# A change to a kernel

A Trainium2 kernel in raw Bass. Each change is traced through the code before it is run; then its result is given, and at the end why.

## The inputs

From the reference program:

~~~python
kernel_name = 'mk_rec_standalone_d1_rec_r8_1de338'
_drawn_inputs = setup_inputs
def setup_inputs(seed: int=0):
    np.random.seed(seed)
    _w = jnp.asarray
    def _rec_inputs():
        import jax
        import jax.numpy as jnp
        _rk = jax.random.key(seed)
        r_hist_items = -0.000161372 + 0.999968 * jax.random.normal(jax.random.fold_in(_rk, 1), (2048, 200, 128), jnp.float32)
        r_hist_mask = jax.random.bernoulli(jax.random.fold_in(_rk, 2), 0.5013, (2048, 200))
        r_hist_age_hours = jax.random.uniform(jax.random.fold_in(_rk, 3), (2048, 200), jnp.float32, 0.0, 168)
        r_hist_popularity = jax.random.uniform(jax.random.fold_in(_rk, 4), (2048, 200), jnp.float32, 0.0, 0.999999)
        return (r_hist_items, r_hist_mask, r_hist_age_hours, r_hist_popularity)
    r_hist_items, r_hist_mask, r_hist_age_hours, r_hist_popularity = _rec_inputs()
    def _L0_rec_setup():
        import jax, jax.numpy as jnp
        import numpy as np
        B, T, D = (512, 200, 128)
        K_SHORT = 5
        key = jax.random.key(seed)
        ks = jax.random.split(key, 8)
        hist_items = jax.random.normal(ks[0], (B, T, D), dtype=jnp.float32)
        hist_mask = jax.random.randint(ks[1], (B, T), 0, 2).astype(bool)
        hist_mask = hist_mask.at[:, 0].set(True)
        hist_age_hours = jax.random.uniform(ks[2], (B, T), dtype=jnp.float32) * 168.0
        hist_popularity = jax.random.uniform(ks[3], (B, T), dtype=jnp.float32)
        s = 1.0 / float(np.sqrt(D))
        Wq = jax.random.normal(ks[4], (D, D), dtype=jnp.float32) * s
        Wk = jax.random.normal(ks[5], (D, D), dtype=jnp.float32) * s
        Wv = jax.random.normal(ks[6], (D, D), dtype=jnp.float32) * s
        gate_w = jax.random.normal(ks[7], (1, 2), dtype=jnp.float32) * 0.5
        gate_b = jnp.zeros((1,), dtype=jnp.float32)
        ln_gamma = jnp.ones((D,), dtype=jnp.float32)
        ln_beta = jnp.zeros((D,), dtype=jnp.float32)
        decay_alpha = jnp.asarray(0.05, dtype=jnp.float32)
        return {'hist_items': hist_items, 'hist_mask': hist_mask, 'hist_age_hours': hist_age_hours, 'hist_popularity': hist_popularity, 'Wq': Wq, 'Wk': Wk, 'Wv': Wv, 'gate_w': gate_w, 'gate_b': gate_b, 'ln_gamma': ln_gamma, 'ln_beta': ln_beta, 'decay_alpha': decay_alpha}
    _L0_rec_all = _L0_rec_setup()
    _L0_rec_in = {k: v for k, v in _L0_rec_all.items() if k in ('Wq', 'Wk', 'Wv', 'gate_w', 'gate_b', 'ln_gamma', 'ln_beta', 'decay_alpha')}
    del _L0_rec_all
    return {'r_hist_items': r_hist_items, 'r_hist_mask': r_hist_mask, 'r_hist_age_hours': r_hist_age_hours, 'r_hist_popularity': r_hist_popularity, 'L0_rec_Wq': _L0_rec_in['Wq'], 'L0_rec_Wk': _L0_rec_in['Wk'], 'L0_rec_Wv': _L0_rec_in['Wv'], 'L0_rec_gate_w': _L0_rec_in['gate_w'], 'L0_rec_gate_b': _L0_rec_in['gate_b'], 'L0_rec_ln_gamma': _L0_rec_in['ln_gamma'], 'L0_rec_ln_beta': _L0_rec_in['ln_beta'], 'L0_rec_decay_alpha': _L0_rec_in['decay_alpha']}
def setup_inputs(seed=0):
    import zlib
    import numpy as np
    out = dict(_drawn_inputs(seed))
    spreads = {'L0_rec_ln_gamma': (1.0, 0.2), 'L0_rec_ln_beta': (0.0, 0.1)}
    factors = {'r_hist_popularity': 64.0, 'L0_rec_gate_w': 8.0}
    for name, (base, spread) in spreads.items():
        noise = np.random.default_rng([zlib.crc32(name.encode()), seed]).standard_normal(out[name].shape)
        drawn = base * np.exp(spread * noise) if base else spread * noise
        out[name] = jnp.asarray(drawn.astype(out[name].dtype))
    for name, factor in factors.items():
        out[name] = (out[name] * factor).astype(out[name].dtype)
    return out
~~~

## The kernel

This version passes the check below. Parts that the changes do not touch are left out, as marked.

~~~python
from contextlib import ExitStack
import concourse.bass as bass
from concourse import mybir
F32 = mybir.dt.float32
BF16 = mybir.dt.bfloat16
I32 = mybir.dt.int32
U8 = mybir.dt.uint8
ALU = mybir.AluOpType
ACT = mybir.ActivationFunctionType
AX_X = mybir.AxisListType.X
P = 128
USERS_PER_CHUNK = 16
CHUNKS = 4
PAIR = 2
STRIP = P // CHUNKS
GROUP = USERS_PER_CHUNK * CHUNKS
BLOCKS = P // USERS_PER_CHUNK
WINDOW = 5
X_SLOTS = 3
UNROLL = 6
TILE_RING = UNROLL // 2
FIRST_LOOP, LOOPS = 5, 4
MASKED = -1.0e30
HALVES = 2
SV = 13
SV_HALF = (SV + 1) // 2
class Step:
    def __init__(self, const, it=None, stride=UNROLL):
        self.const, self.it, self.stride = const, it, stride
# ... lines 30 to 33 left out
    def per(self, n):
        return Step(self.const // n, self.it, self.stride // n)
    def times(self, factor, plus=0):
        if self.it is None:
            return factor * self.const + plus
        return self.it * (factor * self.stride) + (factor * self.const + plus)
    def inside(self, first, end):
        return self.it is not None or first <= self.const < end
def wait(eng, sem, value):
    if not isinstance(value, int) or value > 0:
        eng.wait_ge(sem, value)
def hold(eng, sem, value, held):
    wait(eng, sem, value)
    eng.sem_inc(held, 1)
def run_steps(eng, step, first, last):
    for i in range(first, FIRST_LOOP):
        step(Step(i))
    with eng.Fori(0, LOOPS) as it:
        for u in range(UNROLL):
            step(Step(FIRST_LOOP + u, it))
    for i in range(FIRST_LOOP + UNROLL * LOOPS, last + 1):
        step(Step(i))
def build(nc, items, mask, age, popularity, Wq, Wk, Wv, gate_w, gate_b, ln_gamma, ln_beta, decay_alpha, out):
    USERS, T, D = items.shape
    J = T // BLOCKS
    HALF = [0, (J + 1) // 2, J]
    GROUPS = USERS // GROUP
    TILES = USERS // P
    SP_ = J - SV
    SCALE = 1.0 / float(D) ** 0.5
# ... lines 64 to 71 left out
    with ctx:
        def sb(name, shape, dt=F32):
            return ctx.enter_context(nc.sbuf_tensor(name, shape, dt))
        def ps(name):
            return ctx.enter_context(nc.psum_tensor(name, [P, 512], F32))
        def sem(name):
            return ctx.enter_context(nc.semaphore(name))
# ... lines 79 to 81 left out
        attn_w = sb("attn_w", [P, CHUNKS, J, USERS_PER_CHUNK])
# ... lines 83 to 91 left out
        exp_sums = sb("exp_sums", [P, CHUNKS])
        sums_sb = sb("sums_sb", [P, D])
        mean_t = sb("mean_t", [P, PAIR * USERS_PER_CHUNK, BLOCKS])
        inv_den = sb("inv_den", [P, 1])
        attended = sb("attended", [P, D])
        attended_t = sb("attended_t", [P, P])
        age_n = sb("age_n", [P, T])
        pop_n = sb("pop_n", [P, T])
# ... lines 100 to 116 left out
        result = sb("result", [P, D])
        ident = sb("ident", [P, P])
        own = sb("own", [P, USERS_PER_CHUNK])
        pick = sb("pick", [P, CHUNKS, USERS_PER_CHUNK])
        pick2 = sb("pick2", [P, PAIR, USERS_PER_CHUNK])
        times_i = maskf[:, :].bitcast(I32)
        times = sb("times", [P, T])
        base_i = sb("base_i", [P, 1], I32)
# ... lines 125 to 136 left out
        attn_ps = ps("attn_ps")
        turn_ps = ps("turn_ps")
        max_ps = ps("max_ps")
        val_ps = ps("val_ps")
        mean_t_ps = turn_ps[:, 0:PAIR * USERS_PER_CHUNK]
        max_t_ps = max_ps[0:CHUNKS, 0:P]
        max_p_ps = max_ps[:, P:P + CHUNKS]
        attended_t_ps = val_ps[:, 0:P]
        long_ps = val_ps[:, P:P + D]
        x_loaded = [[sem(f"x_loaded{s}_{n}") for n in range(2 * HALVES)] for s in range(X_SLOTS)]
        x_free = sem("x_free")
        users_loaded = sem("users_loaded")
        consts_loaded = sem("consts_loaded")
        consts_built = sem("consts_built")
# ... lines 151 to 153 left out
        psum_cleared = sem("psum_cleared")
# ... lines 155 to 172 left out
        shifted = sem("shifted")
        exps_ready = sem("exps_ready")
        attn_w_ready = sem("attn_w_ready")
        exp_sums_ready = sem("exp_sums_ready")
        attn_sums_ready = sem("attn_sums_ready")
        inv_den_ready = sem("inv_den_ready")
        attended_ready = sem("attended_ready")
        attended_turned = sem("attended_turned")
# ... lines 181 to 193 left out
        row_idx_ready = sem("row_idx_ready")
# ... lines 195 to 200 left out
        row_base_moved = sem("row_base_moved")
        window_loaded = sem("window_loaded")
        short_sums = sem("short_sums")
# ... lines 204 to 208 left out
        held = {e: sem(f"held_{e}") for e in ("sync", "gpsimd", "vector")}
# ... lines 210 to 214 left out
        def _(sp):
            def load_users(k):
                hold(sp, ctx_sums, k.times(2), held["sync"])
                hold(sp, age_exp_ready, k.times(1), held["sync"])
                at = k.times(1)
                sp.dma_start(mask_n[:, :], mask_t[at]).then_inc(users_loaded, 16)
                sp.dma_start(age_n[:, :], age_t[at]).then_inc(users_loaded, 16)
                sp.dma_start(pop_n[:, :], pop_t[at]).then_inc(users_loaded, 16)
            def load_rows(g, h):
                for q in range(HALVES):
                    hold(sp, x_free, g.times(1, 1 - X_SLOTS), held["sync"])
                    sp.dma_start(x[g.const % X_SLOTS][:, PAIR * h:PAIR * (h + 1), HALF[q]:HALF[q + 1], :]
                                 .rearrange("p c j d -> p c (j d)"),
                                 items_g[g.times(1)][:, PAIR * h:PAIR * (h + 1), HALF[q] * D:HALF[q + 1] * D])\
                      .then_inc(x_loaded[g.const % X_SLOTS][HALVES * h + q], 16)
            def spread_logs(k):
                hold(sp, logs_summed, k.times(1, 1), held["sync"])
# ... lines 232 to 238 left out
            def step(i):
                if i.const % 2 == 0 and i.inside(-2, GROUPS - 2):
                    load_users((i + 2).per(2))
                if i.inside(0, GROUPS):
                    load_rows(i, 0)
                    load_rows(i, 1)
                if i.const % 2 == 0 and i.inside(-2, GROUPS - 2):
                    spread_logs((i + 2).per(2))
            run_steps(sp, step, -2, GROUPS - 1)
        @block.gpsimd
        def _(pool):
            nc.gpsimd.memset(ident[:, :], 0.0).then_inc(consts_built, 1)
            nc.gpsimd.memset(pick[:, :, :], 0.0).then_inc(consts_built, 1)
            nc.gpsimd.memset(own[:, :], 1.0).then_inc(consts_built, 1)
            nc.gpsimd.memset(ones8[:, :], 1.0).then_inc(consts_built, 1)
            nc.gpsimd.memset(tiny[:, 0:1], 1e-12).then_inc(consts_built, 1)
            nc.gpsimd.memset(tiny[:, 1:2], 1e-5).then_inc(consts_built, 1)
            nc.gpsimd.iota(times_i, [[1, T]], base=0, channel_multiplier=0).then_inc(consts_built, 1)
            nc.gpsimd.iota(base_i[:, :], [[0, 1]], base=0, channel_multiplier=T).then_inc(consts_built, 1)
            nc.gpsimd.memset(pick2[:, :, :], 0.0).then_inc(consts_built, 1)
            pool.wait_ge(consts_built, 9)
            nc.gpsimd.affine_select(out=ident[:, :], in_=ident[:, :], compare_op=ALU.not_equal, fill=1.0, base=0,
                                    pattern=[[-1, P]], channel_multiplier=1).then_inc(consts_built, 1)
            nc.gpsimd.affine_select(out=pick[:, :, :], in_=pick[:, :, :], compare_op=ALU.not_equal, fill=1.0, base=0,
                                    pattern=[[-STRIP, CHUNKS], [-1, USERS_PER_CHUNK]], channel_multiplier=1)\
                .then_inc(consts_built, 1)
            nc.gpsimd.affine_select(out=own[:, :], in_=own[:, :], compare_op=ALU.is_ge, fill=0.0, base=0,
                                    pattern=[[-BLOCKS, USERS_PER_CHUNK]], channel_multiplier=1).then_inc(consts_built, 1)
            nc.gpsimd.affine_select(out=pick2[:, :, :], in_=pick2[:, :, :], compare_op=ALU.not_equal, fill=1.0, base=0,
                                    pattern=[[-2 * STRIP, PAIR], [-1, USERS_PER_CHUNK]], channel_multiplier=1)\
                .then_inc(consts_built, 1)
            pool.wait_ge(consts_built, 13)
            nc.gpsimd.affine_select(out=pick2[:, :, :], in_=pick2[:, :, :], compare_op=ALU.not_equal, fill=1.0,
                                    base=-STRIP, pattern=[[-2 * STRIP, PAIR], [-1, USERS_PER_CHUNK]],
                                    channel_multiplier=1).then_inc(consts_built, 1)
            nc.gpsimd.affine_select(out=own[:, :], in_=own[:, :], compare_op=ALU.is_ge, fill=0.0, base=BLOCKS - 1,
                                    pattern=[[BLOCKS, USERS_PER_CHUNK]], channel_multiplier=-1)\
                .then_inc(consts_built, 1)
            pool.wait_ge(weights_ps, 2)
            def multiply(g, c):
                wait(pool, query_copied, g.times(2, c // PAIR + 1))
                wait(pool, scored_a, g.times(CHUNKS, c + 1 - 2))
                nc.gpsimd.tensor_tensor(products[c % 2][:, :, :], x[g.const % X_SLOTS][:, c, SV:J, :],
                                        query_sb[c // PAIR][:, c % PAIR:c % PAIR + 1, :].to_broadcast([P, SP_, D]), ALU.mult)\
                    .then_inc(products_ready, 1)
# ... lines 284 to 293 left out
            def sum_logs(k):
                wait(pool, log_ready, k.times(1, 1))
                wait(pool, penalty_ready, k.times(1, 1))
                nc.gpsimd.tensor_tensor(logs_n[:, :, 0:J], decay[:, :].rearrange("p (t j) -> p t j", t=BLOCKS),
                                        logs_n[:, :, 0:J], ALU.add)\
                    .then_inc(logs_summed, 1)
            def fetch_windows(k):
                wait(pool, row_idx_ready, k.times(1, 1))
                hold(pool, short_sums, k.times(WINDOW + 1), held["gpsimd"])
                for w in range(WINDOW):
                    nc.gpsimd.indirect_dma_start(
                        out=window[:, w, :], out_offset=None, in_=rows[:, :],
                        in_offset=bass.IndirectOffsetOnAxis(ap=row_idx[k.const % TILE_RING][:, 0:1], axis=0),
                        element_offset=w * D).then_inc(window_loaded, 16)
            def step(i):
                odd = i.const % 2 == 1
                if (i - 1).inside(0, GROUPS):
                    multiply(i - 1, 2)
                if not odd and i.inside(-2, GROUPS - 2):
                    sum_logs((i + 2).per(2))
                if (i - 1).inside(0, GROUPS):
                    multiply(i - 1, 3)
                if odd and i.inside(3, GROUPS + 3):
                    fetch_windows((i - 3).per(2))
                if i.inside(0, GROUPS):
                    multiply(i, 0)
                    multiply(i, 1)
                if odd and i.inside(-3, GROUPS - 3):
                    mask_decay((i + 3).per(2))
            run_steps(pool, step, -3, GROUPS + 2)
        @block.scalar
        def _(act):
            nc.scalar.preload_act_table_set("natural_log_exp_and_others")
# ... lines 327 to 334 left out
            act.wait_ge(alpha_v, 2)
            nc.scalar.activation(alpha[:, 3:4], alpha[:, 2:3], ACT.Exp, scale=-1.0).then_inc(alpha_a, 1)
            act.wait_ge(alpha_a, 1)
            nc.scalar.activation(alpha[:, 4:5], alpha[:, 3:4], ACT.Ln, bias=1.0).then_inc(alpha_a, 1)
            act.wait_ge(alpha_v, 5)
            act.wait_ge(consts_built, 9)
            def exp_age(k):
                wait(act, users_loaded, k.times(48, 48))
                wait(act, logs_summed, k.times(1))
                nc.scalar.activation(decay[:, :], age_n[:, :], ACT.Exp, scale=alpha[:, 7:8]).then_inc(age_exp_ready, 1)
            def log_decay(k):
                wait(act, decay_ready, k.times(1, 1))
                nc.scalar.activation(decay[:, :], decay[:, :], ACT.Ln, bias=tiny[:, 0:1]).then_inc(log_ready, 1)
            def exp_gate(k):
                wait(act, gate_chain, k.times(5, 5))
                nc.scalar.activation(ez, abs_z, ACT.Exp, scale=-1.0).then_inc(gate_exp, 1)
            def sum_products(g, c, first, end):
                if first == 0:
                    wait(act, products_ready, g.times(CHUNKS, c + 1))
                for j in range(first, end):
                    ins = nc.scalar.activation(products[c % 2][:, j, :], products[c % 2][:, j, :], ACT.Copy,
                                               accum_out=raw[g.const % 2][:, c, SV + j:SV + j + 1])
                if end == SP_:
                    ins.then_inc(scored_a, 1)
            def exponentials(g):
                wait(act, shifted, g.times(1, 1))
                wait(act, exp_sums_ready, g.times(1))
                wait(act, attn_w_ready, g.times(1))
                nc.scalar.activation(exps[:, :, :], logits[:, :, :], ACT.Exp).then_inc(exps_ready, 1)
            def copy_attended(g):
                wait(act, inv_den_ready, g.times(1, 1))
                wait(act, attended_turned, g.times(1))
                nc.scalar.activation(attended[:, :], attn_ps[:, 0:D], ACT.Copy, scale=inv_den[:, 0:1])\
                    .then_inc(attended_ready, 1)
            def copy_attended_t(k):
                wait(act, attended_turned, k.times(2, 2))
                wait(act, long_ready, k.times(1))
                nc.scalar.activation(attended_t[:, :], attended_t_ps, ACT.Copy).then_inc(attended_copied, 1)
            def copy_sums(g, h):
                wait(act, sums_ready, g.times(2, h + 1))
                wait(act, mean_turned, g.times(2, h))
                nc.scalar.activation(sums_sb[:, :], sums_ps[h][:, 0:D], ACT.Copy).then_inc(sums_copied, 1)
            def copy_mean(g, h):
                wait(act, mean_turned, g.times(2, h + 1))
                wait(act, query_ready, g.times(2, h))
                nc.scalar.activation(mean_t[:, :, :], mean_t_ps.rearrange("p (b t) -> p b t", t=1)
                                     .to_broadcast([P, PAIR * USERS_PER_CHUNK, BLOCKS]), ACT.Copy)\
                    .then_inc(mean_copied, 1)
            def copy_query(g, h):
                wait(act, products_ready, g.times(CHUNKS, PAIR * (h + 1) - CHUNKS))
                wait(act, query_ready, g.times(2, h + 1))
                nc.scalar.activation(query_sb[h][:, :, :].rearrange("p c d -> p (c d)"), query_ps[h][:, 0:PAIR * D],
                                     ACT.Copy).then_inc(query_copied, 1)
            def inverse_deviation(k):
                wait(act, stats_ready, k.times(2, 2))
                nc.scalar.activation(ln_var, mean_var1, ACT.Ln, bias=tiny[:, 1:2]).then_inc(ln_var_ready, 1)
                wait(act, ln_var_ready, k.times(1, 1))
                nc.scalar.activation(rstd, ln_var, ACT.Exp, scale=-0.5).then_inc(rstd_ready, 1)
            def store(k):
                wait(act, result_ready, k.times(1, 1))
                act.dma_start(out_t[k.times(1)], result[:, :]).then_inc(stored, 16)
            def step(i):
                odd = i.const % 2 == 1
                load, behind = i.inside(0, GROUPS), (i - 1).inside(0, GROUPS)
                logs, kl = not odd and i.inside(-2, GROUPS - 2), (i + 2).per(2)
                gates, kg = odd and i.inside(-1, GROUPS - 1), (i + 1).per(2)
                finish, kf = not odd and i.inside(4, GROUPS + 4), (i - 4).per(2)
                if odd and i.inside(5, GROUPS + 5):
                    store((i - 5).per(2))
                if logs:
                    log_decay(kl)
                if behind:
                    sum_products(i - 1, 1, 0, 5)
                if load:
                    copy_sums(i, 0)
                if behind:
                    sum_products(i - 1, 1, 5, 10)
                if load:
                    copy_mean(i, 0)
                if behind:
                    sum_products(i - 1, 1, 10, SP_)
                    sum_products(i - 1, 2, 0, 3)
                if load:
                    copy_query(i, 0)
                if behind:
                    sum_products(i - 1, 2, 3, SP_)
                if behind:
                    sum_products(i - 1, 3, 0, SP_)
                if finish:
                    inverse_deviation(kf)
                if (i - 2).inside(0, GROUPS):
                    copy_attended(i - 2)
                if gates:
                    exp_gate(kg)
                if load:
                    copy_sums(i, 1)
                    sum_products(i, 0, 0, 5)
                    copy_mean(i, 1)
                    sum_products(i, 0, 5, 10)
                if odd and i.inside(3, GROUPS + 3):
                    copy_attended_t((i - 3).per(2))
                if load:
                    copy_query(i, 1)
                if behind:
                    exponentials(i - 1)
                if load:
                    sum_products(i, 0, 10, SP_)
                if odd and i.inside(-3, GROUPS - 3):
                    exp_age((i + 3).per(2))
            run_steps(act, step, -3, GROUPS + 3)
            act.wait_ge(stored, 16 * TILES)
        @block.tensor
        def _(pe):
            pe.wait_ge(consts_loaded, 16 * 8)
            pe.wait_ge(consts_built, 14)
            pe.matmul(max_ps[:, 0:D], wq_sb, wk_sb, start=True, stop=True).then_inc(weights_ps, 1)
            pe.transpose(val_ps[:, 0:D], wv_sb, ident[:, :]).then_inc(weights_ps, 1)
            pe.wait_ge(weights_ready, 2)
            pe.wait_ge(psum_cleared, 4)
            def masked_sums(g, h, q):
                if q == 0:
# ... lines 456 to 465 left out
                if q == HALVES - 1:
                    mm.then_inc(sums_ready, 1)
            def turn_sums(g, h):
                wait(pe, sums_copied, g.times(2, h + 1))
                pe.matmul(mean_t_ps, sums_sb[:, :], pick2[:, :, :].rearrange("p c b -> p (c b)"),
                          start=True, stop=True).then_inc(mean_turned, 1)
            def queries(g, h):
                wait(pe, mean_copied, g.times(2, h + 1))
                wait(pe, scored_v, g.times(2 * CHUNKS, 2 * (PAIR * (h + 1) - CHUNKS)))
                for c in range(PAIR):
                    users = mean_t[:, USERS_PER_CHUNK * c:USERS_PER_CHUNK * (c + 1), :]
                    mm = pe.matmul(query_ps[h][:, D * c:D * (c + 1)], users.rearrange("p b t -> p (b t)"),
                                   qk[:, :], start=True, stop=True)
                mm.then_inc(query_ready, 1)
            def turn_maxes(g):
                wait(pe, maxes_ready, g.times(1, 1))
                pe.transpose(max_t_ps, maxes[:, :], ident[:, :]).then_inc(maxes_turned, 1)
            def spread_gmax(g):
                wait(pe, gmax_ready, g.times(2, 2))
                pe.matmul(max_p_ps, gmax_wide[:, :, :].rearrange("c b t -> c (b t)"),
                          ident[0:CHUNKS, 0:CHUNKS], start=True, stop=True).then_inc(gmax_spread, 1)
            def attention_sums(g, first, end):
                if first == 0:
                    wait(pe, attn_w_ready, g.times(1, 1))
                    wait(pe, attended_ready, g.times(1))
                for j in range(first, end):
                    for c in range(CHUNKS):
                        mm = pe.matmul(attn_ps[STRIP * c:STRIP * c + USERS_PER_CHUNK, 0:D],
                                       attn_w[:, c, j, :], x[g.const % X_SLOTS][:, c, j, :],
                                       start=(j == 0), stop=(j == J - 1))
                if end == J:
                    mm.then_inc(x_free, 1)
                    wait(pe, exp_sums_ready, g.times(1, 1))
                    for c in range(CHUNKS):
                        mm = pe.matmul(attn_ps[STRIP * c:STRIP * c + USERS_PER_CHUNK, D:D + 1],
                                       own[:, :], exp_sums[:, c:c + 1], start=True, stop=True)
                    mm.then_inc(attn_sums_ready, 1)
            def turn_attended(g):
                wait(pe, attended_ready, g.times(1, 1))
                wait(pe, attended_copied, g.per(2).times(1))
                wait(pe, short_sums, g.per(2).times(WINDOW + 1))
                h = g.const % 2
                pe.matmul(attended_t_ps[:, GROUP * h:GROUP * (h + 1)], attended[:, :],
                          pick[:, :, :].rearrange("p c b -> p (c b)"), start=True, stop=True)\
                    .then_inc(attended_turned, 1)
            def project_values(k):
                wait(pe, attended_copied, k.times(1, 1))
                pe.matmul(long_ps, attended_t[:, :], wv_t[:, :], start=True, stop=True).then_inc(long_ready, 1)
            def step(i):
                load, attend, g = i.inside(0, GROUPS), (i - 2).inside(0, GROUPS), i - 2
                if i.const % 2 == 0 and i.inside(4, GROUPS + 4):
                    project_values((i - 4).per(2))
                if load:
                    masked_sums(i, 0, 0)
                    masked_sums(i, 0, 1)
                if attend:
                    attention_sums(g, 0, 8)
                if load:
                    turn_sums(i, 0)
                if attend:
                    attention_sums(g, 8, 18)
                if load:
                    queries(i, 0)
                if attend:
                    attention_sums(g, 18, J)
                if load:
                    masked_sums(i, 1, 0)
                    masked_sums(i, 1, 1)
                if attend:
                    turn_attended(g)
                if load:
                    turn_sums(i, 1)
                if (i - 1).inside(0, GROUPS):
                    turn_maxes(i - 1)
                if load:
                    queries(i, 1)
                if (i - 1).inside(0, GROUPS):
                    spread_gmax(i - 1)
            run_steps(pe, step, 0, GROUPS + 2)
        @block.vector
        def _(dve):
            for bank in (sums_ps[0], sums_ps[1], attn_ps):
                nc.vector.memset(bank[:, :], 0.0).then_inc(psum_cleared, 1)
            dve.wait_ge(psum_cleared, 3)
            nc.vector.memset(attn_ps[:, D:D + 1], 1.0).then_inc(psum_cleared, 1)
            dve.wait_ge(consts_built, 9)
            nc.vector.tensor_copy(times[:, :], times_i).then_inc(consts_cast, 1)
            nc.vector.tensor_copy(row_base[:, :], base_i[:, :]).then_inc(consts_cast, 1)
            dve.wait_ge(consts_loaded, 16 * 8)
# ... lines 555 to 580 left out
            def score(g, c, first, end):
                h = c // PAIR
                if first == 0 and c % PAIR == 0:
                    wait(dve, query_copied, g.times(2, h + 1))
                for j in range(first, end):
                    if j in (0, SV_HALF):
                        wait(dve, scored_v, g.times(2 * CHUNKS, 2 * c - 1 + (j > 0)))
                    ins = nc.vector.tensor_tensor_reduce(
                        unused_v[:, j, :], x[g.const % X_SLOTS][:, c, j, :], query_ps[h][:, D * (c % PAIR):D * (c % PAIR + 1)],
                        1.0, 0.0, ALU.mult, ALU.add, raw[g.const % 2][:, c, j:j + 1])
                    if j in (SV_HALF - 1, SV - 1):
                        ins.then_inc(scored_v, 1)
# ... lines 593 to 615 left out
            def shift(g):
                wait(dve, gmax_spread, g.times(1, 1))
                nc.vector.tensor_tensor(logits[:, :, :], logits[:, :, :],
                                        max_p_ps.rearrange("p (c j) -> p c j", j=1).to_broadcast([P, CHUNKS, J]),
                                        ALU.subtract).then_inc(shifted, 1)
            def build_attention_weights(g):
                wait(dve, exps_ready, g.times(1, 1))
                wait(dve, x_free, g.times(1))
                nc.vector.tensor_tensor(
                    attn_w[:, :, :, :].rearrange("p c j b -> p (c j) b"),
                    exps[:, :, :].rearrange("p c (j b) -> p (c j) b", b=1).to_broadcast([P, CHUNKS * J, USERS_PER_CHUNK]),
                    own[:, :].rearrange("p (j b) -> p j b", j=1).to_broadcast([P, CHUNKS * J, USERS_PER_CHUNK]),
                    ALU.mult).then_inc(attn_w_ready, 1)
                wait(dve, attn_sums_ready, g.times(1))
                nc.vector.tensor_reduce(exp_sums[:, :], exps[:, :, :], AX_X, ALU.add).then_inc(exp_sums_ready, 1)
            def invert_denominators(g):
                wait(dve, attn_sums_ready, g.times(1, 1))
                wait(dve, attended_ready, g.times(1))
                nc.vector.reciprocal(inv_den[:, :], attn_ps[:, D:D + 1]).then_inc(inv_den_ready, 1)
            def count_masks(k):
                wait(dve, users_loaded, k.times(48, 48))
                wait(dve, decay_ready, k.times(1))
                wait(dve, penalty_ready, k.times(1))
                nc.vector.tensor_scalar(maskf[:, :], mask_n[:, :], 1.0, None, ALU.mult, ALU.add, accum_out=cnt)\
                    .then_inc(maskf_ready, 1)
# ... lines 641 to 660 left out
            def window_weights(k):
                wait(dve, user_windows, k.times(4, 3))
                wait(dve, row_base_moved, k.times(1))
                nc.vector.tensor_tensor(row_idx[k.const % TILE_RING][:, :], start, row_base[:, :], ALU.add)\
                    .then_inc(row_idx_ready, 1)
                nc.vector.tensor_scalar(win_w[:, :], times[:, 0:WINDOW], denom, inv_denom, ALU.is_lt, ALU.mult)\
                    .then_inc(user_windows, 1)
# ... lines 668 to 753 left out
            def step(i):
                g, d, odd = i - 1, i - 1, i.const % 2 == 1
                behind, ahead = g.inside(0, GROUPS), i.inside(0, GROUPS)
                logs, kl = not odd and i.inside(-2, GROUPS - 2), (i + 2).per(2)
                gates, kg = odd and i.inside(-1, GROUPS - 1), (i + 1).per(2)
                finish, kf = not odd and i.inside(4, GROUPS + 4), (i - 4).per(2)
                def part(c, first, end):
                    if c >= PAIR and behind:
                        score(g, c, first, end)
                    if c < PAIR and ahead:
                        score(i, c, first, end)
                part(2, 0, 2)
                if logs:
                    bound_counts(kl)
                if gates:
                    window_weights(kg)
# ... lines 770 to 805 left out
                    gate_magnitude(kg)
                if finish:
                    measure_all(kf)
                part(0, 0, 2)
                if (i - 2).inside(0, GROUPS):
                    invert_denominators(i - 2)
                if (i + 1).inside(0, GROUPS):
                    build_mask_weights(i + 1)
                part(0, 2, 5)
# ... lines 815 to 853 left out
                    build_attention_weights(d)
                if gates:
                    gate_weights(kg)
                if odd and i.inside(-3, GROUPS - 3):
                    count_masks((i + 3).per(2))
                part(1, 11, SV)
            run_steps(dve, step, -3, GROUPS + 2)
_INS = ["r_hist_items", "r_hist_mask", "r_hist_age_hours", "r_hist_popularity", "L0_rec_Wq", "L0_rec_Wk",
        "L0_rec_Wv", "L0_rec_gate_w", "L0_rec_gate_b", "L0_rec_ln_gamma", "L0_rec_ln_beta", "L0_rec_decay_alpha"]
def kernel(**inputs):
# ... lines 864 to 868 left out
    for name in _INS:
# ... lines 870 to 873 left out
        args.append(nc.dram_tensor(f"in_{name}_dram", a.shape, mybir.dt.from_np(a.dtype), kind="ExternalInput").ap())
    users, _, dims = inputs["r_hist_items"].shape
    out = nc.dram_tensor("out_0_dram", (users, dims), F32, kind="ExternalOutput").ap()
# ... lines 877 to 880 left out
~~~

## The check

Each version is built for the chip and then run in the instruction-level simulator with its race detector on. The run must end, and the outputs must be finite and agree with the reference within bounds. A version can fail by a data race, a semaphore race, a deadlock, NaN or inf, wrong values, a read of memory that it has not written, or a refusal by the build. The simulator fills memory that was never written with NaN and refuses most reads of bytes that still belong to an earlier tile.

## Change 1, to the kernel above

~~~diff
--- before.py
+++ after.py
@@ -92,8 +92,8 @@
         exp_sums = sb("exp_sums", [P, CHUNKS])
         sums_sb = sb("sums_sb", [P, D])
         mean_t = sb("mean_t", [P, PAIR * USERS_PER_CHUNK, BLOCKS])
-        inv_den = sb("inv_den", [P, 1])
-        attended = sb("attended", [P, D])
+        inv_den = sb("inv_den", [P, 2])
+        attended = sb("attended", [P, 2, D])
         attended_t = sb("attended_t", [P, P])
         age_n = sb("age_n", [P, T])
         pop_n = sb("pop_n", [P, T])
@@ -117,8 +117,7 @@
         result = sb("result", [P, D])
         ident = sb("ident", [P, P])
         own = sb("own", [P, USERS_PER_CHUNK])
-        pick = sb("pick", [P, CHUNKS, USERS_PER_CHUNK])
-        pick2 = sb("pick2", [P, PAIR, USERS_PER_CHUNK])
+        pick = sb("pick", [P, PAIR, USERS_PER_CHUNK])
         times_i = maskf[:, :].bitcast(I32)
         times = sb("times", [P, T])
         base_i = sb("base_i", [P, 1], I32)
@@ -138,11 +137,12 @@
         turn_ps = ps("turn_ps")
         max_ps = ps("max_ps")
         val_ps = ps("val_ps")
+        dens_ps = attn_ps[:, 0:PAIR * (D + 1)].rearrange("p (h w) -> p h w", h=PAIR)[:, :, D]
         mean_t_ps = turn_ps[:, 0:PAIR * USERS_PER_CHUNK]
         max_t_ps = max_ps[0:CHUNKS, 0:P]
         max_p_ps = max_ps[:, P:P + CHUNKS]
         attended_t_ps = val_ps[:, 0:P]
-        long_ps = val_ps[:, P:P + D]
+        long_ps = max_ps[:, P + CHUNKS:P + CHUNKS + D]
         x_loaded = [[sem(f"x_loaded{s}_{n}") for n in range(2 * HALVES)] for s in range(X_SLOTS)]
         x_free = sem("x_free")
         users_loaded = sem("users_loaded")
@@ -221,8 +221,8 @@
                 sp.dma_start(age_n[:, :], age_t[at]).then_inc(users_loaded, 16)
                 sp.dma_start(pop_n[:, :], pop_t[at]).then_inc(users_loaded, 16)
             def load_rows(g, h):
+                hold(sp, x_free, g.times(2, h + 1 - 2 * X_SLOTS), held["sync"])
                 for q in range(HALVES):
-                    hold(sp, x_free, g.times(1, 1 - X_SLOTS), held["sync"])
                     sp.dma_start(x[g.const % X_SLOTS][:, PAIR * h:PAIR * (h + 1), HALF[q]:HALF[q + 1], :]
                                  .rearrange("p c j d -> p c (j d)"),
                                  items_g[g.times(1)][:, PAIR * h:PAIR * (h + 1), HALF[q] * D:HALF[q + 1] * D])\
@@ -255,20 +255,16 @@
             nc.gpsimd.memset(tiny[:, 1:2], 1e-5).then_inc(consts_built, 1)
             nc.gpsimd.iota(times_i, [[1, T]], base=0, channel_multiplier=0).then_inc(consts_built, 1)
             nc.gpsimd.iota(base_i[:, :], [[0, 1]], base=0, channel_multiplier=T).then_inc(consts_built, 1)
-            nc.gpsimd.memset(pick2[:, :, :], 0.0).then_inc(consts_built, 1)
-            pool.wait_ge(consts_built, 9)
+            pool.wait_ge(consts_built, 8)
             nc.gpsimd.affine_select(out=ident[:, :], in_=ident[:, :], compare_op=ALU.not_equal, fill=1.0, base=0,
                                     pattern=[[-1, P]], channel_multiplier=1).then_inc(consts_built, 1)
-            nc.gpsimd.affine_select(out=pick[:, :, :], in_=pick[:, :, :], compare_op=ALU.not_equal, fill=1.0, base=0,
-                                    pattern=[[-STRIP, CHUNKS], [-1, USERS_PER_CHUNK]], channel_multiplier=1)\
-                .then_inc(consts_built, 1)
             nc.gpsimd.affine_select(out=own[:, :], in_=own[:, :], compare_op=ALU.is_ge, fill=0.0, base=0,
                                     pattern=[[-BLOCKS, USERS_PER_CHUNK]], channel_multiplier=1).then_inc(consts_built, 1)
-            nc.gpsimd.affine_select(out=pick2[:, :, :], in_=pick2[:, :, :], compare_op=ALU.not_equal, fill=1.0, base=0,
+            nc.gpsimd.affine_select(out=pick[:, :, :], in_=pick[:, :, :], compare_op=ALU.not_equal, fill=1.0, base=0,
                                     pattern=[[-2 * STRIP, PAIR], [-1, USERS_PER_CHUNK]], channel_multiplier=1)\
                 .then_inc(consts_built, 1)
-            pool.wait_ge(consts_built, 13)
-            nc.gpsimd.affine_select(out=pick2[:, :, :], in_=pick2[:, :, :], compare_op=ALU.not_equal, fill=1.0,
+            pool.wait_ge(consts_built, 11)
+            nc.gpsimd.affine_select(out=pick[:, :, :], in_=pick[:, :, :], compare_op=ALU.not_equal, fill=1.0,
                                     base=-STRIP, pattern=[[-2 * STRIP, PAIR], [-1, USERS_PER_CHUNK]],
                                     channel_multiplier=1).then_inc(consts_built, 1)
             nc.gpsimd.affine_select(out=own[:, :], in_=own[:, :], compare_op=ALU.is_ge, fill=0.0, base=BLOCKS - 1,
@@ -306,20 +302,20 @@
                         in_offset=bass.IndirectOffsetOnAxis(ap=row_idx[k.const % TILE_RING][:, 0:1], axis=0),
                         element_offset=w * D).then_inc(window_loaded, 16)
             def step(i):
-                odd = i.const % 2 == 1
+                even, odd = i.const % 2 == 0, i.const % 2 == 1
+                if even and i.inside(-2, GROUPS - 2):
+                    sum_logs((i + 2).per(2))
                 if (i - 1).inside(0, GROUPS):
                     multiply(i - 1, 2)
-                if not odd and i.inside(-2, GROUPS - 2):
-                    sum_logs((i + 2).per(2))
-                if (i - 1).inside(0, GROUPS):
                     multiply(i - 1, 3)
-                if odd and i.inside(3, GROUPS + 3):
-                    fetch_windows((i - 3).per(2))
+                if even and i.inside(4, GROUPS + 4):
+                    fetch_windows((i - 4).per(2))
                 if i.inside(0, GROUPS):
                     multiply(i, 0)
-                    multiply(i, 1)
                 if odd and i.inside(-3, GROUPS - 3):
                     mask_decay((i + 3).per(2))
+                if i.inside(0, GROUPS):
+                    multiply(i, 1)
             run_steps(pool, step, -3, GROUPS + 2)
         @block.scalar
         def _(act):
@@ -337,7 +333,7 @@
             act.wait_ge(alpha_a, 1)
             nc.scalar.activation(alpha[:, 4:5], alpha[:, 3:4], ACT.Ln, bias=1.0).then_inc(alpha_a, 1)
             act.wait_ge(alpha_v, 5)
-            act.wait_ge(consts_built, 9)
+            act.wait_ge(consts_built, 8)
             def exp_age(k):
                 wait(act, users_loaded, k.times(48, 48))
                 wait(act, logs_summed, k.times(1))
@@ -364,8 +360,10 @@
             def copy_attended(g):
                 wait(act, inv_den_ready, g.times(1, 1))
                 wait(act, attended_turned, g.times(1))
-                nc.scalar.activation(attended[:, :], attn_ps[:, 0:D], ACT.Copy, scale=inv_den[:, 0:1])\
-                    .then_inc(attended_ready, 1)
+                for h in range(2):
+                    ins = nc.scalar.activation(attended[:, h, :], attn_ps[:, (D + 1) * h:(D + 1) * h + D], ACT.Copy,
+                                               scale=inv_den[:, h:h + 1])
+                ins.then_inc(attended_ready, 1)
             def copy_attended_t(k):
                 wait(act, attended_turned, k.times(2, 2))
                 wait(act, long_ready, k.times(1))
@@ -394,59 +392,60 @@
                 wait(act, result_ready, k.times(1, 1))
                 act.dma_start(out_t[k.times(1)], result[:, :]).then_inc(stored, 16)
             def step(i):
-                odd = i.const % 2 == 1
+                even, odd = i.const % 2 == 0, i.const % 2 == 1
                 load, behind = i.inside(0, GROUPS), (i - 1).inside(0, GROUPS)
-                logs, kl = not odd and i.inside(-2, GROUPS - 2), (i + 2).per(2)
                 gates, kg = odd and i.inside(-1, GROUPS - 1), (i + 1).per(2)
-                finish, kf = not odd and i.inside(4, GROUPS + 4), (i - 4).per(2)
-                if odd and i.inside(5, GROUPS + 5):
-                    store((i - 5).per(2))
-                if logs:
-                    log_decay(kl)
-                if behind:
-                    sum_products(i - 1, 1, 0, 5)
+                prepare, kp = odd and i.inside(-3, GROUPS - 3), (i + 3).per(2)
+                finish, kf = odd and i.inside(5, GROUPS + 5), (i - 5).per(2)
+                if even and i.inside(6, GROUPS + 6):
+                    store((i - 6).per(2))
+                if behind:
+                    sum_products(i - 1, 1, 0, 3)
+                if (i - 3).inside(0, GROUPS):
+                    copy_attended(i - 3)
+                if behind:
+                    sum_products(i - 1, 1, 3, 8)
                 if load:
                     copy_sums(i, 0)
                 if behind:
-                    sum_products(i - 1, 1, 5, 10)
+                    sum_products(i - 1, 1, 8, SP_)
                 if load:
                     copy_mean(i, 0)
                 if behind:
-                    sum_products(i - 1, 1, 10, SP_)
-                    sum_products(i - 1, 2, 0, 3)
+                    sum_products(i - 1, 2, 0, 5)
                 if load:
                     copy_query(i, 0)
-                if behind:
-                    sum_products(i - 1, 2, 3, SP_)
-                if behind:
-                    sum_products(i - 1, 3, 0, SP_)
+                if even and i.inside(4, GROUPS + 4):
+                    copy_attended_t((i - 4).per(2))
+                if behind:
+                    sum_products(i - 1, 2, 5, SP_)
+                    sum_products(i - 1, 3, 0, 6)
+                if prepare:
+                    exp_age(kp)
+                if behind:
+                    sum_products(i - 1, 3, 6, SP_)
                 if finish:
                     inverse_deviation(kf)
-                if (i - 2).inside(0, GROUPS):
-                    copy_attended(i - 2)
                 if gates:
                     exp_gate(kg)
                 if load:
+                    sum_products(i, 0, 0, 4)
                     copy_sums(i, 1)
-                    sum_products(i, 0, 0, 5)
+                    sum_products(i, 0, 4, 8)
                     copy_mean(i, 1)
-                    sum_products(i, 0, 5, 10)
-                if odd and i.inside(3, GROUPS + 3):
-                    copy_attended_t((i - 3).per(2))
-                if load:
+                if behind:
+                    exponentials(i - 1)
+                if load:
+                    sum_products(i, 0, 8, SP_)
                     copy_query(i, 1)
-                if behind:
-                    exponentials(i - 1)
-                if load:
-                    sum_products(i, 0, 10, SP_)
-                if odd and i.inside(-3, GROUPS - 3):
-                    exp_age((i + 3).per(2))
-            run_steps(act, step, -3, GROUPS + 3)
+                if prepare:
+                    log_decay(kp)
+            run_steps(act, step, -3, GROUPS + 4)
             act.wait_ge(stored, 16 * TILES)
         @block.tensor
         def _(pe):
             pe.wait_ge(consts_loaded, 16 * 8)
-            pe.wait_ge(consts_built, 14)
+            pe.wait_ge(consts_built, 13)
             pe.matmul(max_ps[:, 0:D], wq_sb, wk_sb, start=True, stop=True).then_inc(weights_ps, 1)
             pe.transpose(val_ps[:, 0:D], wv_sb, ident[:, :]).then_inc(weights_ps, 1)
             pe.wait_ge(weights_ready, 2)
@@ -467,7 +466,7 @@
                     mm.then_inc(sums_ready, 1)
             def turn_sums(g, h):
                 wait(pe, sums_copied, g.times(2, h + 1))
-                pe.matmul(mean_t_ps, sums_sb[:, :], pick2[:, :, :].rearrange("p c b -> p (c b)"),
+                pe.matmul(mean_t_ps, sums_sb[:, :], pick[:, :, :].rearrange("p c b -> p (c b)"),
                           start=True, stop=True).then_inc(mean_turned, 1)
             def queries(g, h):
                 wait(pe, mean_copied, g.times(2, h + 1))
@@ -484,71 +483,81 @@
                 wait(pe, gmax_ready, g.times(2, 2))
                 pe.matmul(max_p_ps, gmax_wide[:, :, :].rearrange("c b t -> c (b t)"),
                           ident[0:CHUNKS, 0:CHUNKS], start=True, stop=True).then_inc(gmax_spread, 1)
-            def attention_sums(g, first, end):
-                if first == 0:
+            def attention_sums(g, h, first, end):
+                if h == 0 and first == 0:
                     wait(pe, attn_w_ready, g.times(1, 1))
                     wait(pe, attended_ready, g.times(1))
+                at_h = (D + 1) * h
                 for j in range(first, end):
-                    for c in range(CHUNKS):
-                        mm = pe.matmul(attn_ps[STRIP * c:STRIP * c + USERS_PER_CHUNK, 0:D],
-                                       attn_w[:, c, j, :], x[g.const % X_SLOTS][:, c, j, :],
-                                       start=(j == 0), stop=(j == J - 1))
+                    for c in range(PAIR):
+                        at = STRIP * (2 * c + j % 2)
+                        mm = pe.matmul(attn_ps[at:at + USERS_PER_CHUNK, at_h:at_h + D],
+                                       attn_w[:, PAIR * h + c, j, :], x[g.const % X_SLOTS][:, PAIR * h + c, j, :],
+                                       start=(j < 2), stop=(j >= J - 2))
                 if end == J:
                     mm.then_inc(x_free, 1)
-                    wait(pe, exp_sums_ready, g.times(1, 1))
-                    for c in range(CHUNKS):
-                        mm = pe.matmul(attn_ps[STRIP * c:STRIP * c + USERS_PER_CHUNK, D:D + 1],
-                                       own[:, :], exp_sums[:, c:c + 1], start=True, stop=True)
-                    mm.then_inc(attn_sums_ready, 1)
+            def softmax_denominators(g):
+                wait(pe, exp_sums_ready, g.times(1, 1))
+                for h in range(2):
+                    for c in range(PAIR):
+                        for at in (2 * STRIP * c, 2 * STRIP * c + STRIP):
+                            mm = pe.matmul(attn_ps[at:at + USERS_PER_CHUNK, (D + 1) * h + D:(D + 1) * (h + 1)],
+                                           own[:, :], exp_sums[:, PAIR * h + c:PAIR * h + c + 1],
+                                           start=True, stop=True)
+                mm.then_inc(attn_sums_ready, 1)
             def turn_attended(g):
                 wait(pe, attended_ready, g.times(1, 1))
                 wait(pe, attended_copied, g.per(2).times(1))
-                wait(pe, short_sums, g.per(2).times(WINDOW + 1))
-                h = g.const % 2
-                pe.matmul(attended_t_ps[:, GROUP * h:GROUP * (h + 1)], attended[:, :],
-                          pick[:, :, :].rearrange("p c b -> p (c b)"), start=True, stop=True)\
-                    .then_inc(attended_turned, 1)
+                for h in range(2):
+                    at = GROUP * (g.const % 2) + PAIR * USERS_PER_CHUNK * h
+                    mm = pe.matmul(attended_t_ps[:, at:at + PAIR * USERS_PER_CHUNK], attended[:, h, :],
+                                   pick[:, :, :].rearrange("p c b -> p (c b)"), start=True, stop=True)
+                mm.then_inc(attended_turned, 1)
             def project_values(k):
                 wait(pe, attended_copied, k.times(1, 1))
+                wait(pe, shifted, k.times(2, 4 if (k + 1).inside(0, TILES) else 2))
                 pe.matmul(long_ps, attended_t[:, :], wv_t[:, :], start=True, stop=True).then_inc(long_ready, 1)
             def step(i):
                 load, attend, g = i.inside(0, GROUPS), (i - 2).inside(0, GROUPS), i - 2
-                if i.const % 2 == 0 and i.inside(4, GROUPS + 4):
-                    project_values((i - 4).per(2))
+                if i.const % 2 == 1 and i.inside(5, GROUPS + 5):
+                    project_values((i - 5).per(2))
                 if load:
                     masked_sums(i, 0, 0)
                     masked_sums(i, 0, 1)
                 if attend:
-                    attention_sums(g, 0, 8)
+                    attention_sums(g, 0, 0, 12)
                 if load:
                     turn_sums(i, 0)
                 if attend:
-                    attention_sums(g, 8, 18)
+                    attention_sums(g, 0, 12, J)
                 if load:
                     queries(i, 0)
-                if attend:
-                    attention_sums(g, 18, J)
+                if (i - 3).inside(0, GROUPS):
+                    turn_attended(i - 3)
                 if load:
                     masked_sums(i, 1, 0)
                     masked_sums(i, 1, 1)
+                if (i - 1).inside(0, GROUPS):
+                    turn_maxes(i - 1)
                 if attend:
-                    turn_attended(g)
+                    attention_sums(g, 1, 0, 12)
                 if load:
                     turn_sums(i, 1)
                 if (i - 1).inside(0, GROUPS):
-                    turn_maxes(i - 1)
+                    spread_gmax(i - 1)
+                if attend:
+                    attention_sums(g, 1, 12, J)
+                    softmax_denominators(g)
                 if load:
                     queries(i, 1)
-                if (i - 1).inside(0, GROUPS):
-                    spread_gmax(i - 1)
-            run_steps(pe, step, 0, GROUPS + 2)
+            run_steps(pe, step, 0, GROUPS + 3)
         @block.vector
         def _(dve):
             for bank in (sums_ps[0], sums_ps[1], attn_ps):
                 nc.vector.memset(bank[:, :], 0.0).then_inc(psum_cleared, 1)
             dve.wait_ge(psum_cleared, 3)
-            nc.vector.memset(attn_ps[:, D:D + 1], 1.0).then_inc(psum_cleared, 1)
-            dve.wait_ge(consts_built, 9)
+            nc.vector.memset(dens_ps, 1.0).then_inc(psum_cleared, 1)
+            dve.wait_ge(consts_built, 8)
             nc.vector.tensor_copy(times[:, :], times_i).then_inc(consts_cast, 1)
             nc.vector.tensor_copy(row_base[:, :], base_i[:, :]).then_inc(consts_cast, 1)
             dve.wait_ge(consts_loaded, 16 * 8)
@@ -620,7 +629,7 @@
                                         ALU.subtract).then_inc(shifted, 1)
             def build_attention_weights(g):
                 wait(dve, exps_ready, g.times(1, 1))
-                wait(dve, x_free, g.times(1))
+                wait(dve, x_free, g.times(2))
                 nc.vector.tensor_tensor(
                     attn_w[:, :, :, :].rearrange("p c j b -> p (c j) b"),
                     exps[:, :, :].rearrange("p c (j b) -> p (c j) b", b=1).to_broadcast([P, CHUNKS * J, USERS_PER_CHUNK]),
@@ -631,7 +640,7 @@
             def invert_denominators(g):
                 wait(dve, attn_sums_ready, g.times(1, 1))
                 wait(dve, attended_ready, g.times(1))
-                nc.vector.reciprocal(inv_den[:, :], attn_ps[:, D:D + 1]).then_inc(inv_den_ready, 1)
+                nc.vector.reciprocal(inv_den[:, :], dens_ps).then_inc(inv_den_ready, 1)
             def count_masks(k):
                 wait(dve, users_loaded, k.times(48, 48))
                 wait(dve, decay_ready, k.times(1))
@@ -661,6 +670,7 @@
             def window_weights(k):
                 wait(dve, user_windows, k.times(4, 3))
                 wait(dve, row_base_moved, k.times(1))
+                wait(dve, window_loaded, k.times(16 * WINDOW, 16 * WINDOW * (1 - TILE_RING)))
                 nc.vector.tensor_tensor(row_idx[k.const % TILE_RING][:, :], start, row_base[:, :], ALU.add)\
                     .then_inc(row_idx_ready, 1)
                 nc.vector.tensor_scalar(win_w[:, :], times[:, 0:WINDOW], denom, inv_denom, ALU.is_lt, ALU.mult)\
@@ -756,13 +766,15 @@
                 behind, ahead = g.inside(0, GROUPS), i.inside(0, GROUPS)
                 logs, kl = not odd and i.inside(-2, GROUPS - 2), (i + 2).per(2)
                 gates, kg = odd and i.inside(-1, GROUPS - 1), (i + 1).per(2)
-                finish, kf = not odd and i.inside(4, GROUPS + 4), (i - 4).per(2)
+                finish, kf = odd and i.inside(5, GROUPS + 5), (i - 5).per(2)
                 def part(c, first, end):
                     if c >= PAIR and behind:
                         score(g, c, first, end)
                     if c < PAIR and ahead:
                         score(i, c, first, end)
                 part(2, 0, 2)
+                if (i - 3).inside(0, GROUPS):
+                    invert_denominators(i - 3)
                 if logs:
                     bound_counts(kl)
                 if gates:
@@ -806,9 +818,9 @@
                     gate_magnitude(kg)
                 if finish:
                     measure_all(kf)
+                if odd and i.inside(-3, GROUPS - 3):
+                    count_masks((i + 3).per(2))
                 part(0, 0, 2)
-                if (i - 2).inside(0, GROUPS):
-                    invert_denominators(i - 2)
                 if (i + 1).inside(0, GROUPS):
                     build_mask_weights(i + 1)
                 part(0, 2, 5)
@@ -854,10 +866,8 @@
                     build_attention_weights(d)
                 if gates:
                     gate_weights(kg)
-                if odd and i.inside(-3, GROUPS - 3):
-                    count_masks((i + 3).per(2))
                 part(1, 11, SV)
-            run_steps(dve, step, -3, GROUPS + 2)
+            run_steps(dve, step, -3, GROUPS + 3)
 _INS = ["r_hist_items", "r_hist_mask", "r_hist_age_hours", "r_hist_popularity", "L0_rec_Wq", "L0_rec_Wk",
         "L0_rec_Wv", "L0_rec_gate_w", "L0_rec_gate_b", "L0_rec_ln_gamma", "L0_rec_ln_beta", "L0_rec_decay_alpha"]
 def kernel(**inputs):
~~~

### Trace

1. The diff, hunk by hunk.
- `inv_den` becomes [P,2] and `attended` [P,2,D]. `pick` becomes [P,2,16], and `pick2` goes.
- `dens_ps` is new in `attn_ps`; `long_ps` moves from `val_ps` to `max_ps` columns 132:260.
- `load_rows` waits once per half on `x_free`, now counted twice per group.
- The `consts_built` counts change on Pool, ACT, PE and DVE.
- Pool: `sum_logs` moves earlier, `fetch_windows` goes to even steps, `mask_decay` goes between multiplies.
- ACT: two copies for `attended`, a new step order, one more step.
- PE: attention per half with even and odd j in separate quadrants, denominators apart, `turn_attended` one step later without its `short_sums` wait, `project_values` with a `shifted` wait.
- DVE: `dens_ps`, `x_free` at 2g, a `window_loaded` wait, finish at odd steps, `count_masks` earlier, one more step.

2. Constants. Eight increments come first: ident, pick, own, ones8, two tiny, two iota. Three selects give 11 and two more give 13. Pool waits for 8 and 11, PE for 13, ACT and DVE for 8. The old PE wait was 14 of 15; the new one is the full total. Any `consts_built` wait in the unseen setup lines cannot be checked.

3. Pick contents. `pick` is 1 at p=64c+b, then also at p=64c+32+b (base -STRIP). That is the old `pick2` pattern, so `turn_sums` is unchanged. Does it suit `attended`? Chunk PAIR*h+c has even j at strip 64c and odd j at 64c+32. The pick sums both and yields columns 64*(g%2)+32h+16c+b, the old user order.

4. PSUM flags. J=25. j=0 starts strips 0 and 64, j=1 starts strips 32 and 96; 23 and 24 stop them. Can half 1's start spoil half 0? The Trainium skill's PSUM page says a start clears bits of the whole bank on the quadrants written, not data. Half 0 has run j=24 before half 1 begins, so no open sum is lost. The denominators follow both halves, each a single matmul. Highest column is 257 of 512.

5. Unwritten partitions. Partitions 16 to 31 of each strip stay 0 from the memset, and `dens_ps` (columns 128 and 257) is set to 1.0 after `psum_cleared` reaches 3. Matmuls name 16 partitions and leave the rest. The reciprocal is 1 and the product 0: no NaN. Both strips of a chunk receive the same full denominator, so even plus odd parts give the full quotient.

6. `attn_ps` handshake. At step i DVE inverts group i-3 after `attn_sums_ready` i-2. ACT copies it twice, incrementing on the second; the ACT queue is strict FIFO. PE's group i-2 opens with `attended_ready` at i-2, so no write overlaps either reader. `inv_den` is rewritten only after the prior `attended_ready`, and `attended` only after `attended_turned`.

7. x slots. Group 5, half 0 waits for 10+1-6=5: both halves of groups 0 and 1, and half 0 of group 2, whose slot is 2 as well. Half 1 waits for 6. Readers on DVE and Pool finish before `attn_w_ready` for that group, which PE waits for. The two quarter DMAs follow one hold in SP program order. `attn_w` is rebuilt at `x_free` 2g, i.e. after all halves of g-1.

8. `long_ps` in `max_ps`. `project_values(k)` runs at step 2k+5. Maxima through group 2k+3 have been spread, and the wait is 2k+4. For k=0 that is 4; k=14 (step 33) gives 32; k=15 gives 32, the number of groups. Every earlier DVE read of maxima is finished. Does a later `turn_maxes` overlap DVE's read of `long_ps`? It waits `maxes_ready` for group i-1 of the same step. `measure_all(kf)` stands before `part(0, 0, 2)`, and the addition of the long term must feed it. The positions of `user_maxes` and `partition_maxes` are left out; if they follow, DVE FIFO closes it. This stays conditional.

9. Removed `short_sums` wait in `turn_attended`. It kept PE off `val_ps` while DVE read `long_ps` there. Now the bank's printed users after setup are `turn_attended` and ACT's `copy_attended_t`. Group 2k+2 waits for `attended_copied` k+1, which follows that ACT read.

10. Order cycles at step i. PE group i-2 needs ACT's copy of i-3, which needs DVE's invert after `part(2,0,2)`; its query came from step i-1 and its denominators from PE step i-1. `copy_attended_t(k)` at step 2k+4 needs `attended_turned` 2k+2, from PE `turn_attended(2k+1)` after `queries(i,0)`; ACT has passed `copy_query(i,0)`. `build_attention_weights(i-1)` waits for PE's second half of i-2, behind `spread_gmax(i-1)` and `turn_sums(i,1)`. The latter needs `copy_sums(i,1)`, behind only four products of chunk 0. No cycle.

11. Log path. At odd 2k-3 ACT runs `exp_age(k)`, Pool `mask_decay(k)`, ACT `log_decay(k)` at the end; at 2k-2 Pool runs `sum_logs(k)` first. `exp_age(k)` needs `logs_summed` k, from step 2k-4. `load_users(k)` is behind `load_rows(2k-3)`, which needs x group 2k-6, freed at PE step 2k-4. It also needs `ctx_sums` 2k. The increment is unseen; DVE's earlier `count_masks` now follows `gate_magnitude`, so context sums feeding the gate come first. `penalty_ready` is unseen too, but previously already gated chunk 3's multiply.

12. Windows. `fetch_windows(k)` is at 2k+4 and finish at 2k+5. `window_weights(k)` is at 2k-1; slot k%3 was last read by fetch k-3 at 2k-2. The new wait is 80(k-2), exactly fetches 0 to k-3; for k=3 it is 80. Fetch k-2 needs tile k-3's `short_sums`, hence its loaded windows, so it cannot fill the count. What of other rings of three? Tile k+3's gate step is 2k+5, the same as finish k. `gate_weights(kg)` stands at the end of the DVE step, after finish. Whether `place_windows` writes a ring earlier is left out.

13. Loop bounds. Loop steps are 5 to 28: `inside(5,...)` starts at 5, even 6 is the first store in the loop, and odd preparations reach 27, below 29. Last steps: copy of group 31 at 34, fetch 15 at 34, project and finish 15 at 35, store 15 at 36. The four extended or kept run limits (Pool 34, PE and DVE 35, ACT 36) cover them. Net SBUF growth is 516-256=260 bytes per partition; the whole sum cannot be formed.

14. Weighing. No printed line yields a certain fault. The riskiest new access is the write of `long_ps` into `max_ps`, closed against earlier readers by `wait(pe, shifted, k.times(2, 4 ...))`, and against later writes by `maxes_ready` if the unseen DVE order is as in step 8. A tile ring reused within one step is the second risk. The deliberate `window_loaded` wait matches the shifted schedule exactly. The forecast is a pass, with a race as the main alternative.

Verdict before the run: it passes the check (chance of passing: 75 in 100).

### Result

The version passed the check.

## Why change 1 passed

A near version failed with a data race:

~~~text
RaceCondition: Single-core race (core 0)
WRITE(row_idx0) without proper synchronization with prior op READ(row_idx0) that updates window_loaded to 80, but this WRITE only waited on window_loaded >= 0.
Prior Instruction I-577 :  PL DMACopy out=[dt.float32@window_set+512:[[640, 128], [1, 128]]] in=[dt.float32@in_r_hist_items_dram_set:[[128, 409600], [1, 128]], dt.int32@row_idx0_set:[[1, 128], [1, 1]], R[Pool_last_index_575]] queue=qPoolDynamic mode=Copy oob_is_err=True cce_op=AluOpType.bypass single_packet=False ant_dge_precooked=False  update:S[window_loaded]+=16
[cut]
~~~

From that version to this one:

~~~diff
--- before.py
+++ after.py
@@ -516,5 +516,5 @@
             def project_values(k):
                 wait(pe, attended_copied, k.times(1, 1))
-                wait(pe, shifted, k.times(2, 4))
+                wait(pe, shifted, k.times(2, 4 if (k + 1).inside(0, TILES) else 2))
                 pe.matmul(long_ps, attended_t[:, :], wv_t[:, :], start=True, stop=True).then_inc(long_ready, 1)
             def step(i):
@@ -671,4 +671,5 @@
                 wait(dve, user_windows, k.times(4, 3))
                 wait(dve, row_base_moved, k.times(1))
+                wait(dve, window_loaded, k.times(16 * WINDOW, 16 * WINDOW * (1 - TILE_RING)))
                 nc.vector.tensor_tensor(row_idx[k.const % TILE_RING][:, :], start, row_base[:, :], ALU.add)\
                     .then_inc(row_idx_ready, 1)
~~~

Each `row_idx` slot returns after `TILE_RING` = 3 tiles, so `window_weights(3)`, at step 5, rewrites the `row_idx0` that `fetch_windows(0)` reads. The change moves that fetch from step 3 to step 4 and `finish` for tile 0 from step 4 to step 5, where `window_weights(kg)` comes first.

Before, the slot rewrite came a step after tile 0's finish. Its wait on the window loads likely protected the slot, though the finishing code's wait is left out. Now the added wait does so: `k.times(16 * WINDOW, 16 * WINDOW * (1 - TILE_RING))` is 240 - 160 = 80 for k = 3, which is all five gathers.

The near version lacks this line. Its message names exactly this pair: a WRITE of `row_idx0` that waited only on `window_loaded >= 0`, against the gather that brings `window_loaded` to 80. The rule comes from the message and agrees with the Trainium skill's DMA page: only the full completion count proves a DMA done.

The other differing line removes a wait that could not be met. For k = 15, `k.times(2, 4)` asks `shifted` for 34, while 32 groups give 32; the new form asks 32. That stall was not run, since the race came first.

On a chip. No chip run of this version is shown, and a pass in the simulator leaves that open.

The trace in hindsight. Step 12 decided it: it recounted the ring reuse and closed it with the wait of 80(k-2). Step 8 correctly closed the last `shifted` wait at 32.

Step 10 is false where it says `copy_sums(i,1)` is "behind only four products of chunk 0". The ACT queue first runs everything placed before that copy in its step, including `inverse_deviation(kf)` and `exp_gate(kg)` at odd steps. These wait for DVE work placed before `build_attention_weights(d)`, so no cycle appears.

Steps 8, 11 and 12 rested partly on left-out lines: the order of maxima, `ctx_sums` and `penalty_ready`, and `place_windows`. The pass settles these doubts for the checker. Step 14 ranked `long_ps` as riskiest; the near run shows the `row_idx` slot was the sharper one.

To carry over. When a change moves a gather or its consumer a step later, recheck each index-ring slot's rewrite against the gather that reads it, and evaluate every new semaphore wait at the last tile against the total increments.
